# A change to a kernel

A Trainium2 kernel in raw Bass. Each change is traced through the code before it is run; then its result is given, and at the end why.

## The inputs

The reference program's inputs, by name, type and shape:

~~~text
x: float32 [3125, 160]
src: int32 [103125]
dst: int32 [103125]
edge_attr_4: float32 [103125, 4]
edge_attr_64: float32 [103125, 64]
node_vec1: float32 [3125, 1]
L0_gnn_lin1_ws: float32 [64, 64]
L0_gnn_lin1_wv: float32 [32, 32]
L0_gnn_fc_w1: float32 [64, 64]
L0_gnn_fc_w2: float32 [64, 224]
L0_gnn_sc_ws: float32 [64, 96]
L0_gnn_sc_wv: float32 [32, 32]
L0_gnn_lin2_ws: float32 [96, 96]
L0_gnn_lin2_wv: float32 [128, 32]
L1_gnn_W1: float32 [64, 64]
L1_gnn_W2: float32 [32, 64]
L1_gnn_W3: float32 [64, 32]
L1_gnn_W4: float32 [32, 32]
L1_gnn_W5: float32 [32, 32]
L1_gnn_Ws: float32 [64, 64]
L1_gnn_Wv: float32 [32, 32]
~~~

## The kernel

This version passes the check below. Parts that the changes do not touch are left out, as marked.

~~~python
import numpy as np
from contextlib import ExitStack
import concourse.bass as bass
from concourse import mybir
F32 = mybir.dt.float32
I32 = mybir.dt.int32
ALU = mybir.AluOpType
ACT = mybir.ActivationFunctionType
AXX = mybir.AxisListType.X
RMAX = bass.bass_isa.ReduceOp.max
P = 128
N = 3125
E = 103125
NT = -(-N // P)
NPAD = NT * P
S_CH, V_CH = 64, 32
VC = 3 * V_CH
D = S_CH + VC
W_N = 2 * S_CH + 3 * V_CH
S_OUT = 96
PRE = S_OUT + VC
TILES = 7
CHUNKS = ((0, 4), (4, 7))
GROUP = TILES * P
UNROLL = 4
GROUPS = -(-E // GROUP)
ITERS = GROUPS // UNROLL
# ... lines 28 to 30 left out
SHORT = tuple(tuple(u == UNROLL - 1 and REAL <= a for a, b in CHUNKS) for u in range(UNROLL))
# ... lines 32 to 35 left out
WIN = 32
# ... lines 37 to 43 left out
PLANES = tuple(n // WIN for n in SUM_N)
S_ALL, V_ALL = S_OUT + S_CH, 2 * VC
assert S_OUT == VC
ROWS = (S_OUT, D // 2)
# ... lines 48 to 50 left out
ROOTS = (0, 18, NT)
BY_ACT = 12
PIECES = ((0, 2), (BY_ACT, 15), (2, 5), (15, 18), (5, 8), (18, 22), (8, BY_ACT), (22, NT))
THIRD = 3
PICKED = ((2,), (0, 2))
MORE_AT = ((), (0,1,2))
PICK_ROWS = ((2,), (0, 1, 2))
PERIOD = 3
# ... lines 59 to 71 stand in the diff
          fc1, fc2, big0, big0_scale, l1_pair, l1_pair_scale, l1_out, l1_out_scale, out):
    table = [nc.dram_tensor(f"node_table_{l}", (NPAD, D), F32, kind="Internal").ap() for l in range(2)]
    first_rows = nc.dram_tensor("first_rows", (P, RAW * D), F32, kind="Internal").ap()
    x_v = x.rearrange("(n p) c -> p n c", p=P)
    out_v = out.rearrange("(n p) c -> p n c", p=P)
    table_v = [t.rearrange("(n p) c -> p n c", p=P) for t in table]
    ctx = ExitStack()
    with ctx:
# ... lines 80 to 83 left out
        def sem(name):
            return ctx.enter_context(nc.semaphore(name))
        acc0_all = sb("acc0", [P, 2, ACC_W])
        acc0 = acc0_all[0:ROWS[0], :, :]
        acc1 = sb("acc1", [P, 2, ACC_W])
        acc = (acc0, acc1[0:ROWS[1], :, :])
        hT = acc1[:, :, 0:NPAD]
        X = sb("X", [P, NT, D])
        H = sb("H", [P, NT, D])
# ... lines 93 to 98 left out
        first = sb("first", [P, GROUPS])
        least = sb("least", [P, 2, GROUPS])
        both = sb("both", [P, 2, GROUPS])
# ... lines 102 to 106 left out
        zero = sb("zero", [P, 1])
        pool_sb = sb("pool_sb", [P, 2])
        eps_col = sb("eps_col", [P, 1])
        warm = sb("warm", [P, 1])
        ident_sb = sb("ident_sb", [P, P])
        iota_sb = sb("iota_sb", [P, WIN])
# ... lines 113 to 115 left out
        lin = sb("lin", [P, S_ALL + V_ALL])
        lin_k = sb("lin_k", [P, S_ALL + V_ALL])
        raw_stats = sb("raw_stats", [P, RAW, 6])
        raw_var = sb("raw_var", [P, RAW, 2])
        raw_k = sb("raw_k", [P, RAW])
# ... lines 121 to 126 left out
        big0_sb = sb("big0_sb", [P, PLANES[0], PRE])
# ... lines 128 to 144 left out
        raw = prod[:, 1, :, :].rearrange("p t c -> p (t c)")[:, 0:RAW * (D + 1)].rearrange("p (t c) -> p t c", c=D + 1)
        rawT = work[:, 0:2 * HID].rearrange("p (s c n) -> p s c n", c=2, n=P)
        blank = prod[:, 0, :, :].rearrange("p t c -> p (t c)")[:, 0:HID]
        big0_k = prod[:, 0, :, :].rearrange("p t c -> p (t c)")[:, 0:PLANES[0] * PRE].rearrange("p (m c) -> p m c", c=PRE)
# ... lines 149 to 151 left out
        sums = ps("sums", [P, 2, 512])
        mixed = ps("mixed", [P, 512])
        hot = mixed[:, 0:TILES * WIN].rearrange("p (t n) -> p t n", n=WIN)
        steps = mixed[:, TILES * WIN:(TILES + 1) * WIN]
        wanted = mixed[:, 512 - P:512]
        BANKS = 4
        CHUNK_N = [slice(c, min(c + 512, NPAD)) for c in range(0, NPAD, 512)]
        batches = [range(b, b + BATCH) for b in range(0, NT, BATCH)]
        x_in = [sem(f"x_in{b}") for b in range(len(batches))]
        dst_in = sem("dst_in")
        lin_in = sem("lin_in")
        a_in = sem("a_in")
        src_in = sem("src_in")
        src_seen = sem("src_seen")
        src_first = sem("src_first")
        blank_set = sem("blank_set")
        blank_used = sem("blank_used")
        raw_in = sem("raw_in")
        raw_step = sem("raw_step")
        raw_root = sem("raw_root")
        raw_scaled = sem("raw_scaled")
        raw_ready = sem("raw_ready")
        raw_turned = sem("raw_turned")
        rawT_ready = sem("rawT_ready")
        raw_done = sem("raw_done")
        first_ready = sem("first_ready")
        first_out = sem("first_out")
        first_landed = sem("first_landed")
        first_back = sem("first_back")
        edges_in = sem("edges_in")
        iota_in = sem("iota_in")
# ... lines 183 to 185 left out
        big0_in = sem("big0_in")
# ... lines 187 to 196 left out
        h0_ready = sem("h0_ready")
        hT_turned = sem("hT_turned")
        hT_ready = sem("hT_ready")
        lin_done = sem("lin_done")
# ... lines 201 to 212 stand in the diff
        pool_seen = sem("pool_seen")
        acc1_clear = sem("acc1_clear")
        node0_done = sem("node0_done")
        sig_ready = sem("sig_ready")
# ... lines 217 to 240 left out
        def load_named(sp, layer, it):
            n = len(PICK_ROWS[layer])
            sp.dma_start(named[:, 0:n, :].rearrange("p u e -> p (u e)"),
                         (src_rows0, src_rows1)[layer][bass.ds(it, 1), :].to_broadcast([P, n * P])).then_inc(named_in[layer], 16)
        def spread(dve, tiles, n, stats_done, var_done):
            for t in tiles:
                last = nc.vector.bn_stats(stats[:, t, :], X[:, t, :])
            last.then_inc(stats_done, 1)
            dve.wait_ge(stats_done, n + 1)
            for t in tiles:
                last = nc.vector.bn_aggr(mean_var[:, t, :], stats[:, t, :])
            last.then_inc(var_done, 1)
        def root(act, tiles, n, var_done, root_done):
            at = slice(tiles[0], tiles[-1] + 1)
            act.wait_ge(var_done, n + 1)
            nc.scalar.activation(rstd[:, at], mean_var[:, at, 1], ACT.Sqrt, bias=eps_col[:, 0:1]).then_inc(root_done, 1)
        def invert(dve, tiles, n, root_done, half_done, ready):
# ... lines 258 to 261 left out
            nc.vector.scalar_tensor_tensor(out=shift[:, at], in0=mean_var[:, at, 0], scalar=-1.0, in1=rstd[:, at],
                                           op0=ALU.mult, op1=ALU.mult).then_inc(ready, 1)
        def normalise(t, ready):
            nc.scalar.activation(H[:, t, :], X[:, t, :], ACT.Relu, scale=rstd[:, t:t + 1], bias=shift[:, t:t + 1]).then_inc(ready, 1)
        class Steps:
            def __init__(self, dve, done):
                self.dve, self.done, self.n = dve, done, 0
            def __call__(self, ins):
                self.n += 1
                ins.then_inc(self.done, 1)
                self.dve.wait_ge(self.done, self.n)
        def sync_head(sp):
            for b, tiles in enumerate(batches):
                sp.dma_start(X[:, tiles[0]:tiles[-1] + 1, :], x_v[:, tiles[0]:tiles[-1] + 1, :]).then_inc(x_in[b], 16)
                if b == 2:
                    sp.dma_start(dst[:], dst_idx).then_inc(dst_in, 16)
            sp.dma_start(src[:, RAW:], src_idx[:, RAW:]).then_inc(src_in, 16)
            sp.dma_start(fc1_sb[:], fc1).then_inc(edges_in, 16)
            sp.dma_start(fc2_sb[:], fc2).then_inc(edges_in, 16)
            load_feat(sp, 0, 0)
# ... lines 282 to 300 stand in the diff
            def raw_rows(tiles):
                for i in tiles:
                    nc.gpsimd.indirect_dma_start(
                        out=raw[:, i, :], out_offset=None, in_=x_node,
                        in_offset=bass.IndirectOffsetOnAxis(ap=src[:, i:i + 1], axis=0),
                    ).then_inc(raw_in, 16)
            nc.gpsimd.memset(blank, 0.0).then_inc(blank_set, 1)
            nc.gpsimd.memset(acc0[:, :, NPAD:ACC_W], 0.0).then_inc(pad_clear, 1)
            nc.gpsimd.memset(pool_sb[:], 0.0).then_inc(pool_set, 1)
# ... lines 310 to 320 stand in the diff
            act.dma_start(lin[:], lin_sc).then_inc(lin_in, 16)
            act.dma_start(lin_k[:], lin_sc_scale).then_inc(lin_in, 16)
            act.dma_start(a_col[:], node_vec).then_inc(a_in, 16)
            act.dma_start(src[:, 0:RAW], src_idx[:, 0:RAW]).then_inc(src_first, 16)
            act.dma_start(iota_sb[:], iota).then_inc(iota_in, 16)
            act.wait_ge(zero_set, 1)
            nc.scalar.activation(warm[:], zero[:], ACT.Sqrt)
            root(act, batches[0], 0, var_step, root_done)
            for t in range(NT):
# ... lines 330 to 333 left out
                if t in ROOT_AT:
                    n = 1 + ROOT_AT.index(t)
# ... lines 336 to 339 left out
        def turn_out(act, t):
            act.wait_ge(hT_turned, t + 1)
            nc.scalar.activation(hT[:, :, t * P:(t + 1) * P], sums[:, t % 2, 0:2 * P].rearrange("p (c n) -> p c n", c=2),
                                 ACT.Copy).then_inc(hT_ready, 1)
        def vector_head(dve):
            then = Steps(dve, setup_step)
            by_group = dst[:].rearrange("p (g t) -> p g t", t=TILES)
            def rows(tiles):
                for t in tiles:
                    dve.wait_ge(lin_done, t + 1)
                    nc.vector.tensor_scalar(H[:, t, :], banks[:, t % BANKS, 0:D], a_col[:, t:t + 1], None,
                                            ALU.mult).then_inc(rows_ready, 1)
# ... lines 352 to 357 left out
            nc.vector.memset(zero[:], 0.0).then_inc(zero_set, 1)
            spread_batch(0)
            dve.wait_ge(lin_in, 48)
            nc.vector.tensor_tensor(lin[:], lin[:], lin_k[:], ALU.mult).then_inc(lin_ready, 1)
# ... lines 362 to 364 left out
            rows(range(0, 1))
            invert_batch(1)
            rows(range(1, 2))
            spread_batch(2)
            rows(range(2, 4))
# ... lines 370 to 372 left out
            then(nc.vector.tensor_reduce(least[:, 0, :], by_group, AXX, ALU.min))
            nc.vector.tensor_scalar(least[:, 0, :], least[:, 0, :], -1.0, None, ALU.mult).then_inc(least_ready, 1)
            rows(range(4, 7))
            spread_batch(3)
            rows(range(7, 9))
            invert_batch(3)
            rows(range(9, 12))
# ... lines 380 to 399 stand in the diff
                                         dst[:].rearrange("p (g t) -> p g t", t=TILES),
                                         first[:].unsqueeze(2).to_broadcast(wide), ALU.subtract))
# ... lines 402 to 411 stand in the diff
            last.then_inc(raw_step, 1)
            dve.wait_ge(raw_step, 2)
# ... lines 414 to 458 stand in the diff
                    if t >= 2:
                        pe.wait_ge(rawT_ready, t - 1)
                    nc.tensor.transpose(sums[:, t % 2, 0:P], raw[:, t, 0:P], ident_sb[:])
                    nc.tensor.transpose(sums[:, t % 2, P:2 * P], raw[:, t, D - P:D], ident_sb[:]).then_inc(raw_turned, 1)
                if t >= 1:
                    u = t - 1
                    pe.wait_ge(rawT_ready, u + 1)
                    if u >= BANKS:
                        pe.wait_ge(first_ready, u - BANKS + 1)
                    for c, (of, cols) in enumerate(((slice(S_OUT, S_ALL), slice(0, S_CH)),
                                                    (slice(S_ALL, S_ALL + VC), slice(S_CH, D)))):
# ... lines 470 to 475 stand in the diff
        def tensor_head(pe):
            pe.wait_ge(blank_set, 1)
            for i in range(5):
                last = nc.tensor.matmul(hid_ps[:], blank[:, 0:P], blank, start=True, stop=True)
            last.then_inc(blank_used, 1)
            pe.wait_ge(lin_ready, 1)
            for t in range(NT + 1):
                if t < NT:
# ... lines 484 to 486 left out
                    nc.tensor.transpose(sums[:, t % 2, 0:P], H[:, t, 0:P], ident_sb[:])
                    nc.tensor.transpose(sums[:, t % 2, P:2 * P], H[:, t, D - P:D], ident_sb[:]).then_inc(hT_turned, 1)
                if t >= 1:
# ... lines 490 to 493 left out
                    for c, (of, cols) in enumerate(((slice(S_OUT, S_ALL), slice(0, S_CH)),
                                                    (slice(S_ALL, S_ALL + VC), slice(S_CH, D)))):
                        last = nc.tensor.matmul(banks[:, u % BANKS, cols], hT[:, c, u * P:(u + 1) * P], lin[:, of],
                                                start=True, stop=True)
                    last.then_inc(lin_done, 1)
            pe.wait_ge(rows_ready, NT)
        class Layer:
            pass
        def edge_layer(layer):
            L = f"l{layer}_"
            own_weights = layer == 0
# ... lines 505 to 512 left out
            prod_done = sem(L + "prod_done")
# ... lines 514 to 524 left out
            match_done = sem(L + "match_done")
# ... lines 526 to 528 left out
            more_at, pick_rows = MORE_AT[layer], PICK_ROWS[layer]
            def picks_of(p):
                return pick_rows if p in more_at else PICKED[layer]
            def picks_before(f, p, e):
                n = len(more_at)
                return len(PICKED[layer]) * f + (n * e + (n if p < 0 else sum(m < p for m in more_at)) if n else 0)
# ... lines 535 to 537 left out
                return picks_before(f, p, e) + i
            def pick_after(o, s, p, ahead):
                u, nxt = (o + ahead) % UNROLL, (o + ahead) // UNROLL
                then = picks_of((p + 1) % PERIOD if nxt and p >= -1 else p)
                if not own_weights and u in then and (s is None or s + ahead < GROUPS):
# ... lines 543 to 549 stand in the diff
            def passes(eng):
                total = eng.value_load(turns_i[0:1, 2:3], min_val=1, max_val=-(-N // WIN))
                return eng.Fori(0, total)
            def pass_over(eng, r):
                end = eng.snap(GROUPS * r + GROUPS)
                eng.wait_ge(acc_done, end)
                eng.sem_inc(pass_left, 1)
            def stages(eng, r, stage, last):
                pass_of[eng] = r
                q = eng.snap(ITERS * r)
                e = eng.snap(PERIODS * r + 0) - 1
                for it in range(LEAD):
                    f = eng.snap(q + it)
                    for o in range(UNROLL):
                        stage(f, it, o, UNROLL * it + o, it - LEAD, e, -1)
                with eng.Fori(0, PERIODS - 1) as k:
                    e = eng.snap(PERIODS * r + k)
# ... lines 567 to 584 left out
            def load_by_row(eng, i, k):
                eng.dma_start(by_row[i][:], src_by_row[bass.ds((PERIODS + 1) * i + k, 1), :]).then_inc(by_row_in[layer][i], 16)
            def fetch_rows(eng, which, i, a, b):
                to = slot(i, UNROLL - 1, TILES - 1)
                for c in range(a, b, AT_ONCE):
# ... lines 590 to 592 left out
                    for k, node in zip(range(c, d), nodes):
                        eng.dma_start(g[k:k + 1, to, :], table[layer][bass.ds(node, 1), :]).then_inc(row_landed[i], 16)
            def begin_rows(eng, i, f, e, again):
                if again:
                    eng.wait_ge(prod_done if own_weights else agg_done, eng.snap((2 if own_weights else 1) * UNROLL * f))
                eng.wait_ge(by_row_in[layer][i], eng.snap(16 * e + 16))
                eng.sem_inc(pass_left, 1)
            def sync(sp):
                if not own_weights:
                    load_named(sp, layer, 0)
                load_by_row(sp, 0, 0)
                with passes(sp) as r:
                    q = sp.snap(ITERS * r)
                    sp.wait_ge((rows_out, rows1_out)[layer], 16 * (len(HEAD_PIECES), len(pieces))[layer])
                    sp.sem_inc(pass_left, 1)
                    e = sp.snap(PERIODS * r)
                    for part in range(PERIOD):
                        sync_turn(sp, sp.snap(q + part), part, part, e, 0)
                    with sp.Fori(1, PERIODS) as k:
                        e = sp.snap(PERIODS * r + k)
                        for part in range(PERIOD):
                            it = sp.snap(PERIOD * k + part)
                            sync_turn(sp, sp.snap(q + it), it, part, e, k)
                    for it in range(PERIOD * PERIODS, ITERS):
# ... lines 617 to 630 stand in the diff
                    rows_end(sp, 0, r)
            def rows_end(eng, i, r):
                eng.wait_ge(by_row_in[layer][i], eng.snap(16 * PERIODS * r + 16 * (PERIODS + 1)))
                eng.sem_inc(pass_left, 1)
# ... lines 635 to 658 left out
            def wait_gathered(eng, f, it, u, h):
                ours = 16 * (CHUNKS[h][1] - CHUNKS[h][0])
                brought = own_weights and u * TILES + CHUNKS[h][1] <= RAW
                if brought and isinstance(it, int) and it == 0:
                    eng.wait_ge(first_ready, u * TILES + CHUNKS[h][1])
                    eng.wait_ge(first_back, eng.snap(pass_of[eng] + 1))
                    return
                turns = eng.snap((ITERS - 1) * pass_of[eng] + it) if SHORT[u][h] or brought else f
                eng.wait_ge(gathered[u][h], ours * turns + (0 if brought else ours))
            def gpsimd(pool):
                def gather(f, it, u):
# ... lines 670 to 672 left out
                    if own_weights and it == 1 and u == 0:
                        pool.wait_ge(first_out, 16)
                    if it:
                        used = pool.snap((2 if own_weights else 1) * (UNROLL * f + (u + 1 - UNROLL)))
                        pool.wait_ge(prod_done if own_weights else agg_done, used)
                        pool.sem_inc(gather_begun, 1)
                    p = (it - LEAD) % PERIOD if it >= LEAD else -1
                    tiles = min(tiles_of(UNROLL * it + u), TILES - fetched(p, UNROLL * it + u, u) - by_row_at(p, u, TILES - 1))
                    ends = [min(b, tiles) for a, b in CHUNKS]
                    for j in range(skip, tiles):
# ... lines 683 to 685 left out
                        nc.gpsimd.indirect_dma_start(
                            out=g[:, slot(p, u, j), :], out_offset=None, in_=table[layer],
                            in_offset=bass.IndirectOffsetOnAxis(ap=src[:, at:at + 1], axis=0),
                        ).then_inc(gathered[u][h], 16 + 16 * missing)
                with passes(pool) as r:
                    q = pool.snap(ITERS * r)
                    pool.wait_ge((rows_out, rows1_out)[layer], 16 * (len(HEAD_PIECES), len(pieces))[layer])
                    pool.sem_inc(gather_begun, 1)
                    for it in range(ITERS):
                        f = pool.snap(q + it)
                        for u in range(UNROLL):
                            gather(f, it, u)
                    if own_weights:
                        pool.wait_ge(raw_in, 16 * RAW)
                        nc.gpsimd.tensor_tensor(pool_sb[:, 1:2], pool_sb[:, 0:1], pool_sb[:, 0:1], ALU.add).then_inc(pool_set, 1)
                        pool.wait_ge(pool_set, pool.snap(r + 2))
                        pool.sem_inc(pool_seen, 1)
                    pass_over(pool, r)
            def scalar(act):
                def silu(f, o, s):
                    act.wait_ge(hid_done, UNROLL * f + (o + 1))
                    if s is None or s >= 2:
                        act.wait_ge(w_done, 2 * UNROLL * f + (2 * o - 2))
                    nc.scalar.activation(hid[:, o % 2, :], hid_ps[:], ACT.Silu,
                                         scale=float(S_CH) ** -0.5).then_inc(silu_done, 1)
                def copy(f, end):
                    act.wait_ge(lin2_done, f + end)
                    nc.scalar.activation(lin_out, lin_ps, ACT.Copy).then_inc(lin2_copied, 1)
                def put(f, p, e, u, i, nxt, first):
                    act.wait_ge(found, pick_number(f, p, e, i, nxt) + 1)
                    if not first:
                        free = UNROLL * nxt + u + 1 - UNROLL
                        if own_weights:
                            act.wait_ge(prod_done, 2 * UNROLL * f + 2 * free)
                        else:
                            act.wait_ge(agg_done, UNROLL * f + free)
                    nc.scalar.activation(g[:, slot(-1, u, TILES - 1), :], found_at[:, i, 0:D], ACT.Copy).then_inc(found_copied, 1)
# ... lines 723 to 735 left out
                def stage(f, it, o, s, p, e, k):
                    if own_weights:
                        if s == GROUPS - 1:
                            nc.scalar.activation(acc[1][:, 1, :], zero[0:ROWS[1], :].to_broadcast([ROWS[1], ACC_W]),
                                                 ACT.Copy).then_inc(acc1_clear, 1)
                        if o == 1:
                            if fetched(p, s, 2):
                                put(f, p, e, 2, 0, 0, s == 1)
                            else:
                                act.sem_inc(found_copied, 1)
# ... lines 746 to 764 left out
            def vector(dve):
# ... lines 766 to 780 left out
                def compare(f, p, e, u, i, nxt, fresh):
                    m = pick_number(f, p, e, i, nxt)
                    if i == 0:
                        dve.wait_ge(named_in[layer], 16 * f + (16 * nxt + 16))
                    if i or not fresh:
                        dve.wait_ge(match_done, m)
                    nc.vector.tensor_copy(wanted, named[:, pick_rows.index(u), :]).then_inc(named_read, 1)
                    dve.wait_ge(named_read, m + 1)
                    if not fresh:
                        dve.wait_ge(found, m if own_weights else m - 1)
                    wide = [P, NT, P]
                    nc.vector.tensor_tensor(match[layer][i], wanted.unsqueeze(1).to_broadcast(wide),
                                            node_id_sb[:].unsqueeze(2).to_broadcast(wide),
                                            ALU.is_equal).then_inc(match_done, 1)
                def products(f, it, o, h, s, p, e):
# ... lines 796 to 798 left out
                    if h and fetched(p, s, u):
                        dve.wait_ge(found_copied, pick_number(f, p, e, picks_of(p).index(u)) + 1)
# ... lines 801 to 807 left out
                    rows = g[:, at[0]:at[-1] + 1:at[1] - at[0] if n > 1 else 1, :]
# ... lines 809 to 828 left out
                    scalars(AT_W2, 1).then_inc(prod_done, 1 if tiles_of(s) == TILES else 2)
                def turn(f, o, s):
# ... lines 831 to 833 left out
                    nc.vector.transpose(turned_all[:, o % UNROLL, 0:planes, :].rearrange("p c n -> p (c n)"),
                                        sums[:, o % 2, 0:width]).then_inc(turn_done, 1)
                def accumulate(f, it, some, end):
                    at = it if end else it - 1
                    bases = [dve.value_load(place_i[0:1, bass.ds(UNROLL * at + o, 1)], min_val=0, max_val=NPAD) for o in some]
                    for o, base in zip(some, bases):
                        if o == 0:
                            dve.wait_ge(lin2_copied, f + end)
                        else:
                            dve.wait_ge(acc_done, UNROLL * f + (o if end else o - UNROLL))
                        to = acc[layer][:, :, bass.ds(base, WIN)]
                        nc.vector.tensor_tensor(to, to, lin_out[:, :, o * WIN:(o + 1) * WIN], ALU.add).then_inc(acc_done, 1)
# ... lines 846 to 852 stand in the diff
                            compare(f, p, e, (o + 2) % UNROLL, *pick_after(o, s, p, 2), s is not None and s + 2 < UNROLL)
                        if s == GROUPS - 2:
                            accumulate(f, it, range(UNROLL), 0)
                        if own_weights:
# ... lines 857 to 859 left out
                            if o == UNROLL - 1 and s != GROUPS - 1:
                                if s == GROUPS - 1 - UNROLL:
                                    dve.wait_ge(named_in[layer], 16 * f + 32)
                                    dve.sem_inc(named_read, 1)
                                    dve.sem_inc(match_done, 1)
                                else:
                                    compare(f, p, e, 2, 0, 1, False)
                    if s is None or 1 <= s <= GROUPS:
                        turn(f, o - 1, None if s is None else s - 1)
                    if s == GROUPS:
# ... lines 870 to 882 left out
            def tensor(pe):
# ... lines 884 to 891 left out
                def edge_weights(f, o, h, s):
                    if h == 0:
                        pe.wait_ge(silu_done, UNROLL * f + (o + 1))
                    if s is None or s >= 1:
                        pe.wait_ge(prod_done, 2 * UNROLL * f + (2 * o + h - 1))
                    a, b = CHUNKS[h]
                    for j in range(2):
                        for part, k in ((TOP, 0), (LOW, 1)):
                            if 2 * h + j < len(part) and part[2 * h + j] < tiles_of(s):
                                at = slice(k * S_CH, (k + 1) * S_CH)
                                last = nc.tensor.matmul(w_ps[:, h, part[2 * h + j] - a, 0:W_N],
                                                        hid[at, o % 2, (2 * h + j) * P:(2 * h + j + 1) * P], fc2_sb[at, :],
                                                        tile_position=(k * S_CH, 0), start=True, stop=True)
                    last.then_inc(w_done, 1 if tiles_of(s) == TILES else 2)
                def aggregate(f, it, o, s, p, e):
# ... lines 907 to 914 left out
                    for j in range(n):
# ... lines 916 to 924 left out
                        if own_weights:
                            for k in range(4):
# ... lines 927 to 930 left out
                                last = nc.tensor.matmul(sums[at, o % 2, 0:width].rearrange("p (m n) -> p m n", n=WIN),
                                                        sel[:, o % 2, j, at], row,
                                                        tile_position=(0, k * WIN), **first_last)
                        else:
                            last = nc.tensor.matmul(sums[:, o % 2, 0:D], sel[:, o % 2, j, :],
                                                    g[:, slot(p, o % UNROLL, j), :], **first_last)
                    last.then_inc(agg_done, 1)
                def find(f, p, e, i, nxt, first=False):
# ... lines 939 to 941 left out
                    for t in range(NT):
                        last = nc.tensor.matmul(found_at[:, i, 0:D], match[layer][i][:, t, :], H[:, t, :],
                                                start=(t == 0), stop=(t == NT - 1))
                    last.then_inc(found, 1)
                def lin2(f, end):
                    pe.wait_ge(turn_done, UNROLL * f + UNROLL * end)
                    for r in range(2):
                        of = PLANES_OF[layer][r]
                        for m in of:
                            last = nc.tensor.matmul(lin_ps[:, r, :].rearrange("p (u n) -> p u n", n=WIN),
# ... lines 952 to 990 left out
        def tensor_mid(pe):
            for t in range(NT):
                if t >= BANKS:
                    pe.wait_ge(val_ready, t - BANKS + 1)
                for r in range(2):
                    last = nc.tensor.transpose(banks[:, t % BANKS, r * S_OUT:(r + 1) * S_OUT], acc0[:, r, t * P:(t + 1) * P],
# ... lines 997 to 1000 left out
            for m in range(PLANES[1]):
                if m >= BANKS:
                    pe.wait_ge(comp_copied, m - BANKS + 1)
                for c in range(2):
                    last = nc.tensor.matmul(banks[:, m % BANKS, 0:D], pair[:, 2 * m + c, :], wout[:, c, :],
# ... lines 1006 to 1027 left out
        def vector_mid(dve):
            n = 0
            for t in range(NT + 2):
# ... lines 1031 to 1045 left out
                if u >= 0:
                    dve.wait_ge(x_ready, u + 1)
                    last = nc.vector.bn_stats(stats[:, u, :], X[:, u, :])
                    if u == parts[n][-1]:
                        last.then_inc(stats1_step, 1)
                        dve.wait_ge(stats1_step, n + 1)
                        for v in parts[n]:
                            last = nc.vector.bn_aggr(mean_var[:, v, :], stats[:, v, :])
# ... lines 1054 to 1056 left out
            for i, own in enumerate(by_dve):
# ... lines 1058 to 1061 left out
                for u in own:
                    last = nc.vector.tensor_scalar(H[:, u, :], X[:, u, :], rstd[:, u:u + 1], shift[:, u:u + 1], ALU.mult, ALU.add)
# ... lines 1064 to 1072 left out
            then = Steps(dve, edge_set)
# ... lines 1074 to 1076 left out
            nc.vector.tensor_tensor(wout[:], wout[:], wout_k[:], ALU.mult).then_inc(weights_ready, 1)
# ... lines 1078 to 1082 left out
        def sync_mid(sp):
            for tiles in pieces:
                at = slice(tiles[0], tiles[-1] + 1)
                if tiles[0] < BY_ACT:
                    sp.wait_ge(h1_ready, tiles[-1] + 1)
                else:
                    sp.wait_ge(h1_by_dve, by_dve.index(tiles) + 1)
                sp.dma_start(table_v[1][:, at, :], H[:, at, :]).then_inc(rows1_out, 16)
        def tensor_tail(pe):
            for b, tiles in enumerate(thirds):
                if b >= BANKS:
                    pe.wait_ge(y_ready, b - BANKS + 1)
                for t in tiles:
                    for r in range(2):
                        c = (t - tiles[0]) * D + r * ROWS[1]
                        last = nc.tensor.transpose(banks[:, b % BANKS, c:c + ROWS[1]], acc[1][:, r, t * P:(t + 1) * P],
                                                   ident_sb[0:ROWS[1], 0:ROWS[1]])
                last.then_inc(node1_done, 1)
# ... lines 1101 to 1115 left out
        with nc.Block() as block:
# ... lines 1117 to 1125 left out
            def _(pool):
                gpsimd_head(pool)
                pool.wait_ge(src_in, 16)
                pool.sem_inc(src_seen, 1)
# ... lines 1130 to 1137 left out
                scalar_mid(act)
                second_layer.scalar(act)
                store(act, 1)
            @block.vector
# ... lines 1142 to 1148 stand in the diff
                vector_tail(dve)
            @block.tensor
            def _(pe):
                tensor_head(pe)
# ... lines 1153 to 1157 left out
def _layer0_planes(ws, wv, sign):
# ... lines 1159 to 1161 left out
    scalars = slice(0, S_OUT)
# ... lines 1163 to 1200 left out
    to = np.zeros((P, S_ALL + V_ALL), np.float32)
# ... lines 1202 to 1287 left out
~~~

## The check

Each version is built for the chip and then run in the instruction-level simulator with its race detector on. The run must end, and the outputs must be finite and agree with the reference within bounds. A version can fail by a data race, a semaphore race, a deadlock, NaN or inf, wrong values, a read of memory that it has not written, or a refusal by the build. The simulator fills memory that was never written with NaN and refuses most reads of bytes that still belong to an earlier tile.

## Change 1, to the kernel above

~~~diff
--- before.py
+++ after.py
@@ -59,13 +59,14 @@
 LEAD = ITERS % PERIOD
 PERIODS = ITERS // PERIOD
 assert LEAD == PERIOD - 1
-ROW_TILES = (1, 2)
+ROW_TILES = (2, 2)
 PARTS = (48, 48, 32)
-SHARES = ((0, 12, 12, 12) + (12,) * 4 + (12, 12, 12, 8), (12,) * 8 + (12, 12, 8, 0))
-AT_ONCE = 8
+SHARES = ((12,) * 8 + (12, 12, 8, 0),) * 2
+AT_ONCE = 12
 assert all(sum(n) == P for n in (PARTS, *SHARES))
 RAW = TILES + CHUNKS[0][1]
 RAW_SLOTS = 4
+RAW_SOON = 8
 HEAD_PIECES = ((0, 5), (5, 10), (10, 15), (15, 20), (20, 23), (23, NT))
 LOAD_CHECK = "a transfer with a computed address is checked against the table's end"
 def build(nc, x, node_vec, x_node, src_idx, src_rows0, src_rows1, src_by_row, node_id, dst_idx, edge_sh, edge_feat, ident, iota, lin_sc, lin_sc_scale,
@@ -201,12 +202,13 @@
         rows_ready = sem("rows_ready")
         rows_out = sem("rows_out")
         setup_step = sem("setup_step")
+        place_step = sem("place_step")
         least_ready = sem("least_ready")
         both_ready = sem("both_ready")
         turns_set = sem("turns_set")
         big0_ready = sem("big0_ready")
         sc_done = [sem(f"sc_done{r}") for r in range(2)]
-        sc_ready = sem("sc_ready")
+        sc_ready = [sem(f"sc_ready{r}") for r in range(2)]
         edge_set = sem("edge_set")
         pad_clear = sem("pad_clear")
         pool_set = sem("pool_set")
@@ -282,19 +284,19 @@
             sp.dma_start(sh[:], edge_sh).then_inc(edges_in, 16)
             sp.dma_start(node_id_sb[:], node_id).then_inc(node_id_in, 16)
             load_named(sp, 0, 0)
+            sp.wait_ge(blank_used, 1)
+            sp.dma_start(big0_sb[:], big0).then_inc(big0_in, 16)
+            sp.dma_start(big0_k, big0_scale).then_inc(big0_in, 16)
             for a, b in HEAD_PIECES:
                 sp.wait_ge(rows_ready, b)
                 sp.dma_start(table_v[0][:, a:b, :], H[:, a:b, :]).then_inc(rows_out, 16)
-            sp.wait_ge(blank_used, 1)
-            sp.dma_start(big0_sb[:], big0).then_inc(big0_in, 16)
-            sp.dma_start(big0_k, big0_scale).then_inc(big0_in, 16)
             load_feat(sp, 1, 1)
+            sp.wait_ge(first_ready, RAW)
+            sp.dma_start(first_rows, g[:, 0:RAW, :].rearrange("p t c -> p (t c)")).then_inc(first_out, 16)
             sp.dma_start(pair[:], l1_pair).then_inc(pair_in, 16)
             sp.dma_start(pair_k[:], l1_pair_scale).then_inc(pair_in, 16)
             sp.dma_start(wout[:], l1_out).then_inc(pair_in, 16)
             sp.dma_start(wout_k[:], l1_out_scale).then_inc(pair_in, 16)
-            sp.wait_ge(first_ready, RAW)
-            sp.dma_start(first_rows, g[:, 0:RAW, :].rearrange("p t c -> p (t c)")).then_inc(first_out, 16)
             sp.sem_inc(first_back, 1)
             sp.wait_ge(turns_set, 1)
         def gpsimd_head(pool):
@@ -310,11 +312,10 @@
             pool.wait_ge(pool_set, 1)
             pool.wait_ge(src_first, 16)
             pool.wait_ge(x_in[-1], 16)
-            raw_rows(range(0, 6))
+            raw_rows(range(RAW))
             pool.wait_ge(least_ready, 1)
             nc.gpsimd.partition_all_reduce(both[:].rearrange("p a g -> p (a g)"),
                                            least[:].rearrange("p a g -> p (a g)"), P, RMAX).then_inc(both_ready, 1)
-            raw_rows(range(6, RAW))
             pool.wait_ge(turns_set, 1)
         def scalar_head(act):
             act.dma_start(ident_sb[:], ident).then_inc(lin_in, 16)
@@ -380,20 +381,27 @@
             spread_batch(4)
             rows(range(12, 13))
             invert_batch(4)
-            rows(range(13, 20))
-            dve.wait_ge(both_ready, 1)
+            for t in range(13, NT):
+                rows(range(t, t + 1))
+                if t == 22:
+                    turns(then)
+                if 15 <= t < 15 + RAW_SOON:
+                    raw_spread(dve, t - 15)
+            for i in range(RAW_SOON, RAW):
+                raw_spread(dve, i)
+        def turns(then):
+            then.dve.wait_ge(both_ready, 1)
             then(nc.vector.tensor_tensor(span[:], both[0:1, 0, :], both[0:1, 1, :], ALU.add))
             then(nc.vector.tensor_reduce(turns_f[:], span[:], AXX, ALU.max))
             then(nc.vector.tensor_copy(turns_i[:, 0:1], turns_f[:]))
             then(nc.vector.tensor_scalar(turns_i[:, 1:2], turns_i[:, 0:1], WIN.bit_length() - 1, None,
                                          ALU.arith_shift_right))
             nc.vector.tensor_scalar(turns_i[:, 2:3], turns_i[:, 1:2], 1.0, None, ALU.add).then_inc(turns_set, 1)
-            rows(range(20, NT))
-            then(nc.vector.tensor_scalar(first[:], both[:, 0, :], -1.0, None, ALU.mult))
-            windows(then)
-            dve.wait_ge(iota_in, 16)
-            then(nc.vector.tensor_copy(steps, iota_sb[:]))
-            dve.wait_ge(turns_set, 1)
+        def raw_spread(dve, i):
+            dve.wait_ge(raw_in, 16 * (i + 1))
+            last = nc.vector.bn_stats(raw_stats[:, i, :], raw[:, i, 0:D])
+            if i == RAW - 1:
+                last.then_inc(raw_step, 1)
         def windows(then):
             wide = [P, GROUPS, TILES]
             then(nc.vector.tensor_tensor(rel[:].rearrange("p (g t) -> p g t", t=TILES),
@@ -402,10 +410,7 @@
             then(nc.vector.tensor_copy(place[:], first[0:1, :]))
             then(nc.vector.tensor_copy(place_i[:], place[:]))
         def vector_raw(dve):
-            dve.wait_ge(raw_in, 16 * RAW)
-            for i in range(RAW):
-                last = nc.vector.bn_stats(raw_stats[:, i, :], raw[:, i, 0:D])
-            last.then_inc(raw_step, 1)
+            then = Steps(dve, place_step)
             dve.wait_ge(raw_step, 1)
             for i in range(RAW):
                 last = nc.vector.bn_aggr(raw_var[:, i, :], raw_stats[:, i, :])
@@ -414,45 +419,46 @@
             for i in range(RAW):
                 nc.vector.tensor_scalar(raw[:, i, 0:D], raw[:, i, 0:D], raw_var[:, i, 0:1], 0.0,
                                         ALU.subtract, ALU.max).then_inc(raw_ready, 1)
-        def vector_first(dve):
             dve.wait_ge(raw_root, 1)
             nc.vector.reciprocal(raw_k[:], raw_k[:]).then_inc(raw_scaled, 1)
             dve.wait_ge(raw_scaled, 1)
             nc.vector.tensor_tensor(raw_k[:], raw_k[:], raw[:, :, D], ALU.mult).then_inc(raw_scaled, 1)
-            dve.wait_ge(big0_in, 32)
-            nc.vector.tensor_tensor(big0_sb[:], big0_sb[:], big0_k, ALU.mult).then_inc(big0_ready, 1)
             dve.wait_ge(raw_scaled, 2)
             for i in range(RAW):
                 dve.wait_ge(raw_done, i + 1)
                 nc.vector.tensor_scalar(g[:, i, :], banks[:, i % BANKS, 0:D], raw_k[:, i:i + 1], None,
                                         ALU.mult).then_inc(first_ready, 1)
-            dve.wait_ge(sc_ready, 2 * len(CHUNK_N))
+                if i == 3:
+                    then(nc.vector.tensor_scalar(first[:], both[:, 0, :], -1.0, None, ALU.mult))
+                    windows(then)
+                if i == 7:
+                    dve.wait_ge(iota_in, 16)
+                    then(nc.vector.tensor_copy(steps, iota_sb[:]))
+        def vector_self(dve):
+            for j, at in enumerate(CHUNK_N):
+                dve.wait_ge(sc_done[1], j + 1)
+                nc.vector.tensor_copy(acc0[:, 1, at], sums[0:S_OUT, 1, 0:at.stop - at.start]).then_inc(sc_ready[1], 1)
+            dve.wait_ge(big0_in, 32)
+            nc.vector.tensor_tensor(big0_sb[:], big0_sb[:], big0_k, ALU.mult).then_inc(big0_ready, 1)
+            dve.wait_ge(sc_ready[0], len(CHUNK_N))
             dve.wait_ge(pad_clear, 1)
             dve.wait_ge(edges_in, 48)
+            dve.wait_ge(turns_set, 1)
         def scalar_self(act):
-            for j, at in enumerate(CHUNK_N):
-                for r in range(2):
-                    act.wait_ge(sc_done[r], j + 1)
-                    nc.scalar.activation(acc0[:, r, at], sums[0:S_OUT, r, 0:at.stop - at.start], ACT.Copy).then_inc(sc_ready, 1)
-                if j == 4:
-                    act.wait_ge(raw_step, 2)
-                    nc.scalar.activation(raw_k[:], raw_var[:, :, 1], ACT.Sqrt, bias=eps_col[:, 0:1]).then_inc(raw_root, 1)
-            nc.scalar.activation(warm[:], zero[:], ACT.Silu)
+            act.wait_ge(raw_step, 2)
+            nc.scalar.activation(raw_k[:], raw_var[:, :, 1], ACT.Sqrt, bias=eps_col[:, 0:1]).then_inc(raw_root, 1)
             for i in range(RAW):
                 act.wait_ge(raw_turned, i + 1)
                 if i >= RAW_SLOTS:
                     act.wait_ge(raw_done, i - RAW_SLOTS + 1)
                 nc.scalar.activation(rawT[:, i % RAW_SLOTS, :, :], sums[:, i % 2, 0:2 * P].rearrange("p (c n) -> p c n", c=2),
                                      ACT.Copy).then_inc(rawT_ready, 1)
+            for j, at in enumerate(CHUNK_N):
+                act.wait_ge(sc_done[0], j + 1)
+                nc.scalar.activation(acc0[:, 0, at], sums[0:S_OUT, 0, 0:at.stop - at.start], ACT.Copy).then_inc(sc_ready[0], 1)
+            nc.scalar.activation(warm[:], zero[:], ACT.Silu)
             act.wait_ge(turns_set, 1)
         def tensor_self(pe):
-            for j, at in enumerate(CHUNK_N):
-                for r, cols in enumerate((slice(0, S_OUT), slice(S_ALL + VC, S_ALL + V_ALL))):
-                    if j:
-                        pe.wait_ge(sc_ready, 2 * (j - 1) + r + 1)
-                    nc.tensor.matmul(sums[0:S_OUT, r, 0:at.stop - at.start], lin[:, cols], hT[:, r, at],
-                                     start=True, stop=True).then_inc(sc_done[r], 1)
-            pe.wait_ge(sc_ready, 2 * len(CHUNK_N))
             for t in range(RAW + 1):
                 if t < RAW:
                     pe.wait_ge(raw_ready, t + 1)
@@ -470,6 +476,14 @@
                         last = nc.tensor.matmul(banks[:, u % BANKS, cols], rawT[:, u % RAW_SLOTS, c, :], lin[:, of],
                                                 start=True, stop=True)
                     last.then_inc(raw_done, 1)
+            for j, at in enumerate(CHUNK_N):
+                for r, cols in enumerate((slice(0, S_OUT), slice(S_ALL + VC, S_ALL + V_ALL))):
+                    if j:
+                        pe.wait_ge(sc_ready[r], j)
+                    nc.tensor.matmul(sums[0:S_OUT, r, 0:at.stop - at.start], lin[:, cols], hT[:, r, at],
+                                     start=True, stop=True).then_inc(sc_done[r], 1)
+            for r in range(2):
+                pe.wait_ge(sc_ready[r], len(CHUNK_N))
             pe.wait_ge(turns_set, 1)
             pe.wait_ge(first_ready, RAW)
             pe.wait_ge(edges_in, 48)
@@ -543,7 +557,7 @@
                     return then.index(u), nxt
                 return None
             def fetched(p, s, u):
-                return u in picks_of(p) and not (own_weights and s is not None and s >= GROUPS - UNROLL)
+                return u in picks_of(p) and not (own_weights and s is not None and not UNROLL <= s < GROUPS - UNROLL)
             found_at = sums[:, 0:1, 256:512] if own_weights else banks
             def tiles_of(s):
                 return REAL if s == GROUPS - 1 else TILES
@@ -617,14 +631,16 @@
                         f = sp.snap(q + it)
                         more_rows(sp, f, it, it - (ITERS - PERIOD), sp.snap(PERIODS * r + (PERIODS - 1)))
                         if it == ITERS - 1:
+                            if own_weights:
+                                sp.wait_ge(prod_done, sp.snap(2 * UNROLL * f + 3))
+                                sp.dma_start(g[:, 0:RAW, :].rearrange("p t c -> p (t c)"), first_rows).then_inc(first_landed, 16)
+                                sp.wait_ge(first_landed, sp.snap(16 * r + 16))
+                                sp.sem_inc(first_back, 1)
                             pass_over(sp, r)
                         for h in range(HALVES):
                             more_feat(sp, f, it, h)
                     end = sp.snap(16 * f + 32)
                     if own_weights:
-                        sp.dma_start(g[:, 0:RAW, :].rearrange("p t c -> p (t c)"), first_rows).then_inc(first_landed, 16)
-                        sp.wait_ge(first_landed, sp.snap(16 * r + 16))
-                        sp.sem_inc(first_back, 1)
                         for h in range(HALVES):
                             sp.wait_ge(feat_in[h], end)
                     sp.wait_ge(named_in[layer], end)
@@ -846,7 +862,12 @@
                 def stage(f, it, o, s, p, e, k):
                     if s == 0:
                         dve.wait_ge(node_id_in, 16)
-                        compare(f, p, e, PICKED[layer][0], 0, 0, True)
+                        if own_weights:
+                            dve.wait_ge(named_in[layer], 16 * f + 16)
+                            dve.sem_inc(named_read, 1)
+                            dve.sem_inc(match_done, 1)
+                        else:
+                            compare(f, p, e, PICKED[layer][0], 0, 0, True)
                     if s is None or s < GROUPS:
                         select(f, it, o, s)
                         if pick_after(o, s, p, 2):
@@ -1142,7 +1163,7 @@
             def _(dve):
                 vector_head(dve)
                 vector_raw(dve)
-                vector_first(dve)
+                vector_self(dve)
                 first_layer.vector(dve)
                 vector_mid(dve)
                 second_layer.vector(dve)
~~~

### Trace

1. The diff, in its order.
- Constants: `ROW_TILES` (1, 2) to (2, 2), new `SHARES`, `AT_ONCE` 8 to 12, `RAW_SOON = 8`.
- Semaphores: `place_step` is new; `sc_ready` becomes a list of two.
- `sync_head`: big0 loads move before the head pieces, `first_out` before the pair loads.
- `gpsimd_head`: all 11 `raw_rows` are issued together, before the all-reduce.
- `vector_head`: `turns` runs at t = 22; `raw_spread` is interleaved and waits on `raw_in` row tile by row tile.
- `vector_raw`/`vector_self`: `first`, `windows` and `steps` move in; DVE copies PSUM bank `sums[:, 1]` to `acc0[:, 1]`.
- `scalar_self` and `tensor_self`: raw work first, self-connection second.
- `fetched`: layer 0 excludes s < 4; DVE `stage` at s = 0 replaces `compare` with two increments.
- `sync`: the restore of `g[:, 0:11]` moves into the last iteration, after `prod_done` reaches 8f + 3.
- The vector block calls `vector_self`.

2. Constants. N = 3125 gives NT = 25. GROUPS = ceil(103125 / 896) = 116, ITERS = 29, LEAD = 2, PERIODS = 9. The new shares sum to 8·12 + 12 + 12 + 8 + 0 = 128, and `PARTS` to 128, so the assert holds. RAW = 7 + 4 = 11. Layer 0's second row tile runs through lines that are left out, which cover the slot map and the engine that issues it. The registers for 12 loads at once are left out too. Nothing printed refuses these values.

3. big0 loads moved up. `big0_k` and `blank` both alias `prod[:, 0]`. Can the DMA overwrite `blank` under the warm-up matmuls? `sp.wait_ge(blank_used, 1)` moved with the loads, and that increment is on the fifth matmul. Those matmuls need only `blank_set`, so `sp` cannot wait on its own later pieces. This closes.

4. `first_out` earlier. It still waits for `first_ready` at 11. Pool's gather at it = 1, u = 0 still waits for `first_out` at 16 before those slots are rewritten. Closed.

5. The raw gathers. Pool now runs `raw_rows(range(RAW))`: eleven `indirect_dma_start` calls, each `.then_inc(raw_in, 16)`, with no wait between them. Their destinations `raw[:, i, :]` are disjoint. The old consumer waited `raw_in` at 16·11 = 176, the full total, which only complete arrival of every DMA can give.

6. The new consumer is `dve.wait_ge(raw_in, 16 * (i + 1))`, then `bn_stats(raw_stats[:, i, :], raw[:, i, 0:D])`. First trip, t = 15, i = 0: threshold 16. Middle, t = 20, i = 5: threshold 96. At t = 22, i = 7: 128. Last, i = 10: 176. Does threshold 16 mean that DMA 0 has landed?

   By the Trainium skill's DMA page, a Pool DMA's 16 consists of one increment per engine, each after that engine's own data. Two in-flight DMAs sharing a semaphore let the later one's early completions fill the earlier one's count. All eleven can be in flight. Twelve engines done with gather 0 and four done with gather 1 also give 16, while part of `raw[:, 0, :]` is unwritten. Placing both on one queue does not order completions by that page.

7. Does another line close it? Before t = 15, DVE waits on `lin_done`, `x_in`-derived work and the batch semaphores, none of which follow a raw gather. `both_ready`, waited on inside `turns` at t = 22, comes from a Pool instruction after the gathers were issued, and issue is not landing. Pool's own `pool.wait_ge(raw_in, 16 * RAW)` stands in the layer, much later. Only i = 10 has a threshold that is the total. The suspicion therefore stands for i = 0 to 9: the wait can be met by different sets of increments. The surrounding code separates such cases: `x_in` has a semaphore per batch, and `src_first` is separate from `src_in`.

8. Raw statistics onward. `raw_step` is incremented at i = 10 only, and `bn_aggr` waits for it. `raw_step` 2 releases the ACT square root, `raw_root` the reciprocal. `turns` increments `turns_set`; `vector_self` waits for it before `value_load` can occur. `first` and `windows` use `then` on the new `place_step`, counting from zero, and `first` is computed from `both` after `both_ready`. These close.

9. PSUM after the swap. Raw transposes fill `sums[:, t % 2]`; for t ≥ 2 the PE waits `rawT_ready` t − 1. Before the first self matmul, the u = 10 trip waited `rawT_ready` 11, so ACT has left both banks. Then ACT reads bank 0 and DVE bank 1, and `pe.wait_ge(sc_ready[r], j)` guards each reuse separately. The chunk counts are 7 for 3200 columns, and both ends wait for 7. No bank meeting appears. The split of `sc_ready` also keeps two engines off one counter.

10. `fetched` and s = 0. At s = 2, u = 2, nothing is picked now, and the gather brings all seven tiles because `TILES - fetched(...)` is 7. Scalar's branch at o = 1 increments `found_copied` instead. DVE increments `named_read` and `match_done` once, so at s = 3 the compare with m = 1 finds `match_done` 1. It also waits for `found` 1, whose skip on the PE is in lines left out. The existing skip at s = 111 uses the same pair of increments, and no disagreement is printed.

11. The restore. In it = 28, `prod_done` at 8f + 3 counts u = 0's two halves and u = 1's first half, the readers of slots 0 to 10 if slots run 7u + j (the map is left out). Products are layer 0's readers of `g`, and Pool's next pass begins after `acc_done`. `first_back` rises to r + 2 only after that pass's it = 0 waits were met. No cycle shows: of `sp`'s loads, the products up to there need only those issued in earlier iterations.

12. Weighing. Reorderings in steps 3, 4, 9 and 11 are covered by printed waits. The uncovered place is the partial wait on `raw_in` in step 6. It is met in the head, before any layer runs. Its first form is a count that different DMA increments can satisfy; the read of unfinished `raw` rows is its consequence. The forecast is a semaphore race on `raw_in`. The remaining doubt is whether the detector takes same-queue Pool gathers as ordered.

Verdict before the run: it fails with a semaphore race (chance of passing: 21 in 100).

### Result

The version failed with a semaphore race.

~~~text
SemaphoreRace: DVE (I-14678) waits for semaphore $113 raw_in >= 16, which can be met by Pool (I-4215) (incremented it to 16) and also by Pool (I-4245) (incremented it to 176): on hardware the wait may pass after either.
~~~

## Trying a fix

Step 6 found this fault. The DVE wait I-14678 is the i = 0 wait in `raw_spread`: Pool's I-4215, likely gather 0, and I-4245, reaching the total 16 · 11 = 176, can both meet its threshold 16 on `raw_in`. The waits for i = 1 to 9 carry the same slip.

~~~diff
--- before.py
+++ after.py
@@ -68,4 +68,6 @@
 RAW_SLOTS = 4
 RAW_SOON = 8
+RAW_PART = 4
+RAW_COUNTS = [min(RAW_PART, RAW - a) for a in range(0, RAW, RAW_PART)]
 HEAD_PIECES = ((0, 5), (5, 10), (10, 15), (15, 20), (20, 23), (23, NT))
 LOAD_CHECK = "a transfer with a computed address is checked against the table's end"
@@ -168,5 +170,5 @@
         blank_set = sem("blank_set")
         blank_used = sem("blank_used")
-        raw_in = sem("raw_in")
+        raw_in = [sem(f"raw_in{b}") for b in range(len(RAW_COUNTS))]
         raw_step = sem("raw_step")
         raw_root = sem("raw_root")
@@ -306,5 +308,5 @@
                         out=raw[:, i, :], out_offset=None, in_=x_node,
                         in_offset=bass.IndirectOffsetOnAxis(ap=src[:, i:i + 1], axis=0),
-                    ).then_inc(raw_in, 16)
+                    ).then_inc(raw_in[i // RAW_PART], 16)
             nc.gpsimd.memset(blank, 0.0).then_inc(blank_set, 1)
             nc.gpsimd.memset(acc0[:, :, NPAD:ACC_W], 0.0).then_inc(pad_clear, 1)
@@ -399,5 +401,5 @@
             nc.vector.tensor_scalar(turns_i[:, 2:3], turns_i[:, 1:2], 1.0, None, ALU.add).then_inc(turns_set, 1)
         def raw_spread(dve, i):
-            dve.wait_ge(raw_in, 16 * (i + 1))
+            dve.wait_ge(raw_in[i // RAW_PART], 16 * RAW_COUNTS[i // RAW_PART])
             last = nc.vector.bn_stats(raw_stats[:, i, :], raw[:, i, 0:D])
             if i == RAW - 1:
@@ -713,5 +715,6 @@
                             gather(f, it, u)
                     if own_weights:
-                        pool.wait_ge(raw_in, 16 * RAW)
+                        for b, n in enumerate(RAW_COUNTS):
+                            pool.wait_ge(raw_in[b], 16 * n)
                         nc.gpsimd.tensor_tensor(pool_sb[:, 1:2], pool_sb[:, 0:1], pool_sb[:, 0:1], ALU.add).then_inc(pool_set, 1)
                         pool.wait_ge(pool_set, pool.snap(r + 2))
~~~

Gathers 0 to 3, 4 to 7 and 8 to 10 get a semaphore each, and every wait asks for its full total of 64, 64 or 48, so no partial count remains. Pool issues all gathers before waiting on `least_ready`, so DVE's larger waits close no cycle. Two semaphores more are needed than before. The main risk is a second fault behind this one, in the skipped find of layer 0, the second row tile or the restore, which rest on left-out lines. Chance of passing: 66 in 100.

The patched version passed the check.

The pass confirms that waits for the full 64, 64 and 48 end the race on `raw_in` and that no second fault shows in the check; the patched version was not run on a chip. The patch cures the fault and keeps the interleaving. It gives up row-by-row waiting: row 0 now waits for gathers 0 to 3. One semaphore for each of the eleven gathers would have kept it.

## Why change 1 failed

The deciding rule is on the Trainium skill's DMA page: each participating engine posts +1 after its own data, so two in-flight DMAs sharing a semaphore can fill each other's count. Before the change, both printed waits on `raw_in` asked for the total. That page reports stale reads measured on trn2 in one test program, so a chip could feed `bn_stats` unfinished `raw` rows; this kernel's own case was not run.

The trace in hindsight. Step 6 decided it, with step 7 testing for a closing line. The result settles step 12's doubt: gathers issued from one Pool queue are not taken as ordered completions. Step 10's "brings all seven tiles" drops the `by_row_at` term of the same printed expression; that function's definition is left out, so the claim is unproven, and its m = 1 rests on the partly hidden `pick_number`. Step 11's slot map and step 2's second row tile also rest on left-out lines, as marked there. The pass of the patched version reports no fault in those places in the simulator.

To carry over. When one wait for the total of several in-flight DMAs is split into earlier partial waits, check that every increment a threshold does not count is ordered after the wait or after the increments that the wait counts; otherwise a later DMA's engines can fill the count.
